# A change to a kernel

A Trainium2 kernel in Tile for eight cores. Each change is traced through the code before it is run; then its result is given, and at the end why.

## The inputs

From the reference program:

~~~python
kernel_name = 'mk_audio_tower_d1_tok_aud1d512_c5a754'
~~~

The reference program's inputs, by name, type and shape, before any split over the cores:

~~~text
x: bfloat16 [64, 80000]
L0_attn_Wk: bfloat16 [512, 32]
L0_attn_bk: bfloat16 [32]
L0_attn_Wq: bfloat16 [512, 32]
L0_attn_bq: bfloat16 [32]
L0_attn_Wv: bfloat16 [512, 512]
L0_attn_bv: bfloat16 [512]
L0_attn_set_weights: bfloat16 [4]
L0_attn_pos_freqs: bfloat16 [8]
L0_attn_Wg: bfloat16 [512, 512]
L0_attn_bg: bfloat16 [512]
L0_attn_pos_weight: bfloat16 [1]
L0_attn_Wo: bfloat16 [512, 512]
L0_attn_bo: bfloat16 [512]
L0_ffn_Wg: bfloat16 [512, 16]
L0_ffn_bg: bfloat16 [16]
L0_ffn_We: bfloat16 [16, 512, 512]
L0_ffn_be: bfloat16 [16, 512]
~~~

## The kernel

This version passes the check below. Parts that the changes do not touch are left out, as marked.

~~~python
import numpy as np
import ml_dtypes
import concourse.bass as bass
from concourse import mybir
from concourse.libnrt import PhysicalAddress, logical_to_physical_core_id, get_dma_mask_from_physical
BF = mybir.dt.bfloat16
F32 = mybir.dt.float32
U32 = mybir.dt.uint32
ACT = mybir.ActivationFunctionType
ALU = mybir.AluOpType
ENG = mybir.EngineType
PI = 3.1415925
NTOK = 157
PADT = 160
EPS = 1e-5
def input_shard_spec():
    return {"x": (("core_a", "core_b", "hbm"), None)}
def _consts():
# ... lines 19 to 29 left out
    c["dt"] = np.stack([D[0::2, :256].T, D[1::2, :256].T]).astype(np.float32).astype(bf)
    M = np.concatenate([0.5 * (Dc[:, :256] + Dc[:, 511:255:-1]), 0.5 * (Dc[:, :256] - Dc[:, 511:255:-1])], 1)
    c["dc"] = np.ascontiguousarray(M.reshape(4, 128, 4, 8, 16).transpose(3, 1, 0, 2, 4).reshape(8, 128, 256)).astype(np.float32).astype(bf)
    tp = np.arange(128)[:, None]
    tt = np.arange(PADT)[None, :]
    main = (tp <= tt).astype(np.float32)
    p = np.arange(128)
    bd = np.zeros((128, 4, 32), np.float32)
    for q in range(128):
        bd[q, q // 32, q % 32:] = 1.0
    valid = np.zeros((128, 4), np.float32)
    for q in range(128):
        if q % 32 < NTOK - 128:
            valid[q, q // 32] = 1.0
    c["cb"] = np.concatenate([np.eye(128), main, bd.reshape(128, 128), valid, np.ones((128, 1)), np.zeros((128, 3))], 1).astype(np.float32).astype(bf)
    f = np.zeros((128, 16 + 320 + 16), np.float32)
    cosrow = (p % 64) < 32
    f[:, 0] = np.where(cosrow, -1.0, 1.0)
    f[:, 1] = np.where(cosrow, -PI / 2, 0.0)
    f[:, 2] = np.where((p % 16) < 8, 0.25, 0.0)
    sidx = (p % 32) // 8
    for q in range(128):
        f[q, 3 + sidx[q]] = 1.0
        f[q, 7 + q // 32] = 1.0
    f[:, 11] = -0.5
    f[:, 12] = 0.5
    f[:, 16:176] = np.arange(PADT)[None, :]
    f[:, 176:336] = 1.0 / np.sqrt((np.arange(PADT)[None, :] + 1.0) * 8.0)
    f[:, 336:352] = np.arange(16)[None, :]
    c["cf"] = f
    c["dbar"] = dbar.astype(np.float32)[None, :].astype(bf)
    return c
def kernel(tc, ins, outs):
    nc = tc.nc
    out = outs[0]
    x = ins["x"]
    P = {k[3:]: v for k, v in ins.items() if k.startswith("L0_")}
    C = {k: nc.inline_tensor(v, name="c_" + k) for k, v in _consts().items()}
    V, S, G, T = nc.vector, nc.scalar, nc.gpsimd, nc.tensor
# ... lines 69 to 75 stand in the diff
            return psp.tile([128, 512], F32, name=name, tag="P", bufs=5)
        def pst():
# ... lines 78 to 84 stand in the diff
            e.dma_start(out=xg[g][:, 0:4, :], in_=x[4 * g:4 * g + 4, 0:65536].rearrange("b (p f) -> p b f", f=512))
            for j in range(4):
                e2.dma_start(out=xg[g][32 * j:32 * j + 28, 4, :],
                             in_=x[4 * g + j, 65536:156 * 512].rearrange("(p f) -> p f", f=512))
            e2.dma_start(out=xg[g][28:128:32, 4, 0:128], in_=x[4 * g:4 * g + 4, 156 * 512:80000])
        cb = cst.tile([128, 424], BF, name="cb")
        cf = cst.tile([128, 352], F32, name="cf")
# ... lines 92 to 104 stand in the diff
        nc.sync.dma_start(out=dc[:].rearrange("p k m -> p (k m)"), in_=C["dc"][bass.ds(pid, 1), :, :].rearrange("e p m -> p (e m)"))
        nc.sync.dma_start(out=wkq[:, :, 0:32], in_=wr(P["attn_Wk"]))
# ... lines 107 to 134 stand in the diff
        maskm = cb[:, 128:288]
        maskbd = cb[:, 288:416]
        validt = cb[:, 416:420]
        ones = cb[:, 420:421]
        def exp_neg(dst, z, shape, nm):
            th = wrk.tile(shape, F32, name=nm + "th")
            S.activation(th[:], z, ACT.Tanh, scale=0.5)
            dn = wrk.tile(shape, F32, name=nm + "dn")
            V.tensor_scalar(dn[:], th[:], -1.0, 1.0, ALU.mult, ALU.add)
            V.reciprocal(dn[:], dn[:])
            V.scalar_tensor_tensor(dst, th[:], 1.0, dn[:], ALU.add, ALU.mult)
        bkq = cst.tile([128, 1], F32, name="bkq")
        bg2 = cst.tile([128, 4], F32, name="bg2")
        swf = cst.tile([128, 4], F32, name="swf")
        swm = cst.tile([128, 1], F32, name="swm")
        swe = cst.tile([128, 4], F32, name="swe")
        sws = cst.tile([128, 1], F32, name="sws")
        wsel = cst.tile([128, 1], F32, name="wsel")
        wsj = cst.tile([128, 4], F32, name="wsj")
        wn = cst.tile([128, 160], BF, name="wn")
        cs = cst.tile([128, 1], F32, name="cs")
        csh = cst.tile([128, 1], F32, name="csh")
        def prep0():
            V.tensor_copy(bkq[:], bcol[:, 0:1])
            V.tensor_scalar(bg2[:], bgc[:], 0.5, None, ALU.mult)
            V.tensor_copy(swf[:], sw[:])
            V.reduce_max(swm[:], swf[:], axis=mybir.AxisListType.X)
            V.tensor_scalar(swf[:], swf[:], swm[:], None, ALU.subtract)
            exp_neg(swe[:], swf[:], [128, 4], "sw")
            V.reduce_sum(sws[:], swe[:], axis=mybir.AxisListType.X)
            V.reciprocal(sws[:], sws[:])
            V.tensor_tensor(wsj[:], swe[:], cf[:, 3:7], ALU.mult)
            V.reduce_sum(wsel[:], wsj[:], axis=mybir.AxisListType.X)
            V.tensor_scalar(wsel[:], wsel[:], sws[:], 0.5, ALU.mult, ALU.mult)
            V.tensor_scalar(wn[:], cf[:, 176:336], wsel[:], None, ALU.mult)
# ... lines 170 to 177 stand in the diff
        fg = fgt[:, :, :]
        def fw():
            pk_ = ps("pfk")
            for k in range(4):
                T.matmul(pk_[0:64, 0:64], lhsT=dc[:, k, :], rhs=wkq[:, k, :], start=(k == 0), stop=(k == 3))
            V.tensor_copy(fsl[:, 0:128].rearrange("p (a b n) -> p a b n", a=2, b=2),
                          pk_[0:64, 0:64].rearrange("p (a n) -> p a n", a=2)[:, :, None, :].to_broadcast([64, 2, 2, 32]))
            for n, w in ((128, wv), (640, wg)):
                pp = ps("pf")
# ... lines 187 to 202 stand in the diff
        atl = [cst.tile([128, 2, 4, 32], BF, name=f"atl{g}") for g in range(2)]
        def prep():
            frf = cst.tile([128, 1], F32, name="frf")
            V.tensor_copy(frf[64:80, :], fr[64:80, :])
            pf = cst.tile([128, 160], F32, name="pf")
            pr = cst.tile([128, 160], F32, name="pr")
            h = slice(64, 80)
            V.tensor_scalar(pf[h, :], cf[h, 16:176], frf[h, :], cf[h, 2:3], ALU.mult, ALU.add)
            V.tensor_scalar(pr[h, :], pf[h, :], 12582912.0, None, ALU.add)
            V.tensor_scalar(pr[h, :], pr[h, :], 12582912.0, None, ALU.subtract)
            V.tensor_tensor(pf[h, :], pf[h, :], pr[h, :], ALU.subtract)
            pk = cst.tile([128, 160], BF, name="pk")
            S.activation(pk[h, :], pf[h, :], ACT.Sin, scale=2 * PI)
            pq = cst.tile([128, 160], BF, name="pq")
            V.scalar_tensor_tensor(pq[h, :], pk[h, :], cs[h, :], cf[h, 176:336], ALU.mult, ALU.mult)
            pqn = cst.tile([128, 160], BF, name="pqn")
            V.scalar_tensor_tensor(pqn[h, :], pk[h, :], csh[h, :], cf[h, 176:336], ALU.mult, ALU.mult)
            for g in range(2):
                V.tensor_copy(kT[g][h, :, :], pk[h, None, :].to_broadcast([16, 4, 160]))
                V.tensor_copy(qT[g][h, :, :], pqn[h, None, :].to_broadcast([16, 4, 160]))
            pa = ps("pa")
            T.matmul(pa[:, 0:160], lhsT=pk[h, 0:128], rhs=pq[h, :], start=True, stop=True)
            pb = ps("pb")
            pkt = cst.tile([128, 4, 32], BF, name="pkt")
            V.tensor_copy(pkt[h, :, :], pk[h, None, 128:160].to_broadcast([16, 4, 32]))
            T.matmul(pb[:, 0:128], lhsT=pkt[h, :, :].rearrange("p a b -> p (a b)"),
                     rhs=pq[h, None, 128:160].to_broadcast([16, 4, 32]), start=True, stop=True)
            for g in range(2):
                G.tensor_copy(amat[1][:, 4, :], amat[0][:, 4, :]) if g else V.tensor_tensor(amat[g][:, 4, :], pa[:, 0:160], maskm, ALU.mult)
                G.tensor_copy(atl[1][:, 1, :, :], atl[0][:, 1, :, :]) if g else V.tensor_tensor(atl[g][:, 1, :, :].rearrange("p a b -> p (a b)"), pb[:, 0:128], maskbd, ALU.mult)
# ... lines 233 to 240 stand in the diff
        idx = two([128, 4, 8], "idx", U32)
# ... lines 242 to 262 stand in the diff
            V.tensor_tensor(var, mu, mu, ALU.mult)
            V.scalar_tensor_tensor(var, ssq, 1.0 / 512, var, ALU.mult, ALU.subtract)
            V.tensor_scalar(var, var, EPS, None, ALU.add)
# ... lines 266 to 272 stand in the diff
            S.activation(j1[:], xg[g][:, i, :], ACT.Square, accum_out=ssq1[g][:, i:i + 1])
        def mean1(g, i):
            j2 = wrk.tile([128, 512], BF, name="junkv", bufs=1)
            V.scalar_tensor_tensor(j2[:], xg[g][:, i, :], 1.0, dbar[:], ALU.mult, ALU.mult, accum_out=mu1[g][:, i:i + 1])
        def fold(E, g, i, m):
            E.tensor_tensor(uvs[g][:, i, 256 * m:256 * m + 256], xg[g][:, i, 0:256], xg[g][:, i, 511:255:-1],
                            ALU.subtract if m else ALU.add)
        def r1calc(g):
            var = wrk.tile([128, 5], F32, name="var1")
            rstd(var[:], ssq1[g][:], mu1[g][:], r1[g][:], 5)
            return var
        def s1calc(g, var):
            V.tensor_tensor(s1[g][:], var[:], r1[g][:], ALU.mult)
# ... lines 286 to 292 stand in the diff
            for c in range(4):
                T.transpose(pt[:, c, :], xss[g, i][:, 128 * c:128 * c + 128], ident)
            f = S.copy if E is S else E.tensor_copy
            if i < 4:
                f(xT[g][:, :, i, 0:128], pt[:])
            else:
                f(xTt[g][:], pt[:])
        def trt(g):
            G.tensor_copy(xT[g][:, :, :, 128:160], xTt[g][:].rearrange("p c (j t) -> p c j t", j=4))
        def kq(g, u):
            pk_ = ps("pkq")
            o = pk_[:, 0:320]
            for c in range(4):
                T.matmul(o, lhsT=fkq[:, c, :], rhs=xT[g][:, c, 2 * u:2 * u + 2, :], start=(c == 0), stop=(c == 3))
            t = wrk.tile([128, 320], F32, name="tkq")
            S.activation(t[:], o, ACT.Tanh, bias=bkq[:])
            V.scalar_tensor_tensor(t[:], t[:], cf[:, 0:1], t[:], ALU.mult, ALU.max)
            S.activation(kT[g][0:64, 2 * u:2 * u + 2, :], t[0:64, :].rearrange("p (b t) -> p b t", b=2), ACT.Sin,
                         scale=PI, bias=cf[0:64, 1:2])
            q = wrk.tile([128, 2, 160], BF, name="qraw")
            S.activation(q[64:128, :, :], t[64:128, :].rearrange("p (b t) -> p b t", b=2), ACT.Sin,
                         scale=PI, bias=cf[64:128, 1:2])
            V.tensor_tensor(qT[g][0:64, 2 * u:2 * u + 2, :], q[64:128, :, :],
                            wn[64:128, None, :].to_broadcast([64, 2, 160]), ALU.mult)
        def vval(g, i):
            if vv[g] is None:
                alloc(vv, g, "vv")
            pp = ps("pv")
            for c in range(4):
                T.matmul(pp[:], lhsT=tok(xT[g], xTt[g], c, i), rhs=fv[:, c, :], start=(c == 0), stop=(c == 3))
            V.tensor_tensor(vv[g][:, i, :], pp[:], bv[:], ALU.add)
        def gt(g, u, d):
            if th[g] is None:
                alloc(th, g, "th", (128, 4, 4, 160))
            pp = ps("pg")
            for c in range(4):
                T.matmul(pp[:, 0:320], lhsT=fg[:, c, 128 * d:128 * d + 128], rhs=xT[g][:, c, 2 * u:2 * u + 2, :],
                         start=(c == 0), stop=(c == 3))
            S.activation(th[g][:, d, 2 * u:2 * u + 2, :], pp[:, 0:320].rearrange("p (b t) -> p b t", b=2), ACT.Tanh,
                         scale=0.5, bias=bg2[:, d:d + 1])
        def am(g, u):
            pp = ps("pA")
            for b in range(2):
                T.matmul(pp[:, 160 * b:160 * b + 160], lhsT=kT[g][0:80, 2 * u + b, 0:128], rhs=qT[g][0:80, 2 * u + b, :],
                         start=(b == 0), stop=(b == 1), skip_group_check=True)
            V.tensor_tensor(amat[g][:, 2 * u:2 * u + 2, :], pp[:, 0:320].rearrange("p (b t) -> p b t", b=2),
                            maskm[:, None, :].to_broadcast([128, 2, 160]), ALU.mult)
        def amt(g):
            pp = ps("pAt")
            G.tensor_copy(kTt[g][0:80, :, :], kT[g][0:80, :, 128:160])
            T.matmul(pp[:, 0:128], lhsT=kTt[g][0:80, :, :].rearrange("p a b -> p (a b)"), rhs=qT[g][0:80, :, 128:160], start=True, stop=True)
            V.tensor_tensor(atl[g][:, 0, :, :].rearrange("p a b -> p (a b)"), pp[:, 0:128], maskbd, ALU.mult)
        def hs(g, i):
            if base[g] is None:
                alloc(base, g, "base")
            pp = ps("ph")
            for e in range(2):
# ... lines 350 to 356 stand in the diff
        bss = {}
        def hsb(g, i):
            G.tensor_tensor(base[g][:, i, :], bss[g, i][:], bo[:], ALU.add)
        def av(g, u, d):
            if tg[g] is None:
                alloc(tg, g, "tg", (128, 4, 4, 160))
            pp = pst2()
            dsl = slice(128 * d, 128 * d + 128)
            for b in range(2):
                j = 2 * u + b
                T.matmul(pp[:, b, 0:320], lhsT=vv[g][:, j, dsl], rhs=amat[g][:, j:5:4 - j, :], start=True, stop=False,
                         skip_group_check=True)
                T.matmul(pp[:, b, 0:320].rearrange("p (s t) -> p s t", s=2)[:, :, 128:160],
                         lhsT=vv[g][:, 4, dsl], rhs=atl[g][:, :, j, :], start=False, stop=True, skip_group_check=True)
            tm = wrk.tile([128, 2, 160], F32, name="tm")
            V.scalar_tensor_tensor(tm[:], th[g][:, d, 2 * u:2 * u + 2, :], 1.0, pp[:, :, 0:160], ALU.add, ALU.mult)
            V.tensor_tensor(tg[g][:, d, 2 * u:2 * u + 2, :], tm[:], pp[:, :, 160:320], ALU.add)
            G.tensor_copy(tgt[g][:, d, 64 * u:64 * u + 64].rearrange("p (j t) -> p j t", j=2), tg[g][:, d, 2 * u:2 * u + 2, 128:160])
        def rows(g, u):
            return slice(0, 128) if g == 0 else slice(64 * u, 64 * u + 64)
# ... lines 377 to 382 stand in the diff
                k = (1, 2, 4, 5)[i]
                for d in range(4):
                    T.matmul(pp[:], lhsT=tg[g][:, d, i, 0:128], rhs=wo[:, d, :], start=(d == 0), stop=(d == 3))
            else:
                q = rows(g, u)
                k = 3 * u
                for d in range(4):
# ... lines 390 to 424 stand in the diff
            V.tensor_copy(mh[:], pm[:, 0:8])
            V.tensor_tensor(ml[:], pm[:, 0:8], mh[:], ALU.subtract)
            pl = ps("pl")
            n = 0
            for j in range(2):
                for m in (mh, ml):
                    for c in range(4):
                        T.matmul(pl[:, 16 * j:16 * j + 16], lhsT=m[:, 2 * c + j:2 * c + j + 1].to_broadcast([128, 128]),
# ... lines 433 to 439 stand in the diff
                V.max(mx[:, j, :], lg[:, j, :])
                V.max_index(idx[g][:, j0 + j, :], mx[:, j, :], lg[:, j, :])
                iv = nc.sync.value_load(idx[g][0:1, j0 + j, 0:1], min_val=0, max_val=15)
# ... lines 443 to 467 stand in the diff
            pp = ps("py")
# ... lines 469 to 488 stand in the diff
                r = arm.logical % 8
                root = arm.logical - r
                rootp = logical_to_physical_core_id(root, arm.node_id_4, trn_type="TRN2")
                pa_ = PhysicalAddress.from_phys(rootp, node_id=arm.node_id_4)
                m = get_dma_mask_from_physical(arm.pa.phys, rootp)
                if r:
                    for g, i, u in lst:
                        q = slice(0, 128) if i < 4 else rows(g, u)
                        cc.remote_dma(land[g, i, u][q, r - 1, :], ot[g][q, i, :], remote_sem=cc.sems[lst0.index((g, i, u))], pid=pa_.pnc,
                                      routing_id=pa_.rid, dma_engine_mask=m)
                else:
                    tot = 0
                    for k in range(1, 8):
                        ph = logical_to_physical_core_id(root + k, arm.node_id_4, trn_type="TRN2")
                        tot += bin(get_dma_mask_from_physical(ph, rootp)).count("1")
                    cc.wait_entry_barrier(synchronizes=[land[ch][:] for ch in lst0])
                    for g, i, u in lst:
                        js = range(4) if g == 0 else range(2 * u, 2 * u + 2)
                        if i < 4:
                            nc.sync.dma_start(out=ov[4 * g + i, 0:128, 0, :], in_=ot[g][:, i, :])
                        else:
                            for j in js:
                                nc.sync.dma_start(out=ov[4 * g + j, 128:NTOK, 0, :], in_=ot[g][32 * j:32 * j + NTOK - 128, 4, :])
                        cc.wait_inc(cc.sems[lst0.index((g, i, u))], tot, acquire=[land[g, i, u][:]])
                        if i < 4:
                            nc.sync.dma_start(out=ov[4 * g + i, 0:128, 1:8, :], in_=land[g, i, u][:])
                        else:
                            for j in js:
                                nc.sync.dma_start(out=ov[4 * g + j, 128:NTOK, 1:8, :], in_=land[g, i, u][32 * j:32 * j + NTOK - 128, :, :])
        CH = [(0, 0, 0), (0, 1, 0), (0, 2, 0), (0, 3, 0), (0, 4, 1), (1, 0, 0), (1, 1, 0), (1, 4, 0), (1, 2, 0), (1, 3, 0), (1, 4, 1)]
        def inter(*lists):
            items = []
            for k, l in enumerate(lists):
                for n, f in enumerate(l):
                    items.append(((n + 0.5) / len(l), k, f))
            for _, _, f in sorted(items, key=lambda t: t[:2]):
# ... lines 525 to 625 stand in the diff
~~~

## The check

Each version is built for the chip and then run in the instruction-level simulator with its race detector on. The run must end, and the outputs must be finite and agree with the reference within bounds. A version can fail by a data race, a semaphore race, a deadlock, NaN or inf, wrong values, a read of memory that it has not written, or a refusal by the build. The simulator fills memory that was never written with NaN and refuses most reads of bytes that still belong to an earlier tile. Tile gives a tile its slot at its first write; tiles of one tag take their slots in the order in which the code first writes them, while other ready work may be reordered; a deadlock over slots is found when the kernel is built.

## Change 1, to the kernel above

~~~diff
--- before.py
+++ after.py
@@ -69,7 +69,7 @@
     We = P["ffn_We"]
     with tc.sbuf_pool(name="cst", bufs=1) as cst, \
          tc.sbuf_pool(name="wrk", bufs=2) as wrk, \
-         tc.sbuf_pool(name="wep", bufs=6) as wep, \
+         tc.sbuf_pool(name="wep", bufs=5) as wep, \
          tc.psum_pool(name="ps", bufs=1) as psp:
         S.preload_act_table_set("silu_and_others")
         def ps(name="ps"):
@@ -78,7 +78,7 @@
             return psp.tile([128, 4, 128], BF, name="pst", tag="A", bufs=1)
         def pst2():
             return psp.tile([128, 2, 512], F32, name="pst2", tag="T", bufs=1)
-        xg = [cst.tile([128, 5, 512], BF, name=f"xg{g}", tag="L", bufs=8) for g in range(2)]
+        xg = [cst.tile([128, 5, 512], BF, name=f"xg{g}", tag="L", bufs=10) for g in range(2)]
         for g in range(2):
             V.memset(xg[g][:, 4, :], 0.0)
         def load_x(g, e, e2):
@@ -92,13 +92,13 @@
         dbar = cst.tile([128, 512], BF, name="dbarb")
         dc = cst.tile([128, 4, 64], BF, name="dcs")
         dt = cst.tile([128, 4, 256], BF, name="dts")
-        wv = cst.tile([128, 4, 512], BF, name="wv", tag="L", bufs=8)
-        wg = cst.tile([128, 4, 512], BF, name="wg", tag="L", bufs=8)
+        wv = cst.tile([128, 4, 512], BF, name="wv", tag="L", bufs=10)
+        wg = cst.tile([128, 4, 512], BF, name="wg", tag="L", bufs=10)
         wo = cst.tile([128, 4, 512], BF, name="wo")
         wkq = cst.tile([128, 4, 64], BF, name="wkq")
         wr = lambda w: w.rearrange("(c p) d -> p c d", p=128)
         S.dma_start(out=dbar[:], in_=C["dbar"][0:1, :].to_broadcast([128, 512]))
-        load_x(0, nc.sync, S)
+        load_x(0, nc.sync, G)
         nc.sync.dma_start(out=wv[:], in_=wr(P["attn_Wv"]))
         nc.sync.dma_start(out=wg[:], in_=wr(P["attn_Wg"]))
         pid = nc.sync.partition_id()
@@ -107,28 +107,29 @@
         nc.sync.dma_start(out=wkq[:, :, 32:64], in_=wr(P["attn_Wq"]))
         nc.sync.dma_start(out=cf[:], in_=C["cf"][:, :])
         nc.sync.dma_start(out=cb[:], in_=C["cb"][:, :])
-        load_x(1, nc.sync, nc.sync)
         nc.sync.dma_start(out=dt[:], in_=C["dt"].rearrange("e (c p) k -> p (e c) k", p=128))
         def bcast(name, vec, n):
             t = cst.tile([128, n], BF, name=name)
-            G.dma_start(out=t[:], in_=vec[None, :].to_broadcast([128, n]))
+            nc.sync.dma_start(out=t[:], in_=vec[None, :].to_broadcast([128, n]))
             return t
+        bo = bcast("bo", P["attn_bo"], 512)
+        load_x(1, nc.sync, nc.sync)
         bcol = cst.tile([128, 4], BF, name="bcol")
         for i, b in enumerate(("bk", "bk", "bq", "bq")):
-            G.dma_start(out=bcol[32 * i:32 * i + 32, 0:1], in_=P["attn_" + b][:, None])
+            S.dma_start(out=bcol[32 * i:32 * i + 32, 0:1], in_=P["attn_" + b][:, None])
         bgc = cst.tile([128, 4], BF, name="bgc")
         with nc.allow_non_contiguous_dma(reason="small bias"):
-            G.dma_start(out=bgc[:], in_=P["attn_bg"].rearrange("(c p) -> p c", p=128))
+            nc.sync.dma_start(out=bgc[:], in_=P["attn_bg"].rearrange("(c p) -> p c", p=128))
         fr = cst.tile([128, 1], BF, name="fr")
         for o in (64, 72):
-            G.dma_start(out=fr[o:o + 8, :], in_=P["attn_pos_freqs"][:, None])
+            nc.sync.dma_start(out=fr[o:o + 8, :], in_=P["attn_pos_freqs"][:, None])
         bv = bcast("bv", P["attn_bv"], 512)
-        bo = bcast("bo", P["attn_bo"], 512)
         sw = bcast("sw", P["attn_set_weights"], 4)
         pw = bcast("pw", P["attn_pos_weight"], 1)
         fbg = bcast("fbg", P["ffn_bg"], 16)
         fwg = cst.tile([128, 4, 16], BF, name="fwg")
         nc.sync.dma_start(out=fwg[:], in_=wr(P["ffn_Wg"]))
+        nc.sync.dma_start(out=wo[:], in_=wr(P["attn_Wo"]))
         bea = cst.tile([16, 512], BF, name="bea")
         nc.sync.dma_start(out=bea[:], in_=P["ffn_be"][:, :])
         ident = cb[:, 0:128]
@@ -170,8 +171,8 @@
             S.activation(cs[:], pw[:], ACT.Tanh, scale=0.5)
             V.tensor_scalar(cs[:], cs[:], 0.5, 0.5, ALU.mult, ALU.add)
             V.tensor_scalar(csh[:], cs[:], -0.5, None, ALU.mult)
-        fkv = cst.tile([128, 4, 640], BF, name="fkv")
-        fgt = cst.tile([128, 4, 512], BF, name="fgt")
+        fkv = cst.tile([128, 4, 640], BF, name="fkv", tag="g5", bufs=12)
+        fgt = cst.tile([128, 4, 512], BF, name="fgt", tag="g5", bufs=12)
         fsl = cst.tile([64, 1152], BF, name="fsl")
         fkq = fkv[:, :, 0:128]
         fv = fkv[:, :, 128:640]
@@ -187,16 +188,12 @@
                 for k in range(4):
                     T.matmul(pp[0:64, :], lhsT=dc[:, k, :], rhs=w[:, k, :], start=(k == 0), stop=(k == 3))
                 S.copy(fsl[:, n:n + 512], pp[0:64, :])
-        def bcast_f():
-            parts = ((fkv, fsl[:, 0:640]), (fgt, fsl[:, 640:1152]))
-            with tc.collective(replica_groups=[list(range(8))], shared_outs=[f[:] for f, _ in parts], sems=2, alternate_barrier_sems=True) as cc:
-                for n, (dst, src) in enumerate(parts):
-                    cc.remote_dma_broadcast_einops(dst[:], src, remote_sem=cc.sems[n], repeat="R (c p) f -> S (R p) c f", sizes={"c": 4})
-                for n, (dst, src) in enumerate(parts):
-                    cc.wait_inc(cc.sems[n], 16, acquire=[dst[:]])
-        def late_loads():
-            V.tensor_copy(wo[0:1, 0, 0:1], fkv[0:1, 0, 0:1])
-            nc.sync.dma_start(out=wo[:], in_=wr(P["attn_Wo"]))
+        parts = ((fkv, fsl[:, 0:640]), (fgt, fsl[:, 640:1152]))
+        def bcast_f(cc):
+            for n, (dst, src) in enumerate(parts):
+                cc.remote_dma_broadcast_einops(dst[:], src, remote_sem=cc.sems[n], repeat="R (c p) f -> S (R p) c f", sizes={"c": 4})
+            for n, (dst, src) in enumerate(parts):
+                cc.wait_inc(cc.sems[n], 16, acquire=[dst[:]])
         kT = [cst.tile([128, 4, 160], BF, name=f"kT{g}") for g in range(2)]
         qT = [cst.tile([128, 4, 160], BF, name=f"qT{g}") for g in range(2)]
         amat = [cst.tile([128, 5, 160], BF, name=f"amat{g}") for g in range(2)]
@@ -233,8 +230,8 @@
         def two(shape, nm, dtype=BF):
             return [cst.tile(shape, dtype, name=f"{nm}{g}") for g in range(2)]
         def big(nm, n=5):
-            return [cst.tile([128, n, 512], BF, name=f"{nm}{g}", tag="g5", bufs=11) for g in range(2)]
-        xT = two([128, 4, 4, 160], "xT")
+            return [cst.tile([128, n, 512], BF, name=f"{nm}{g}", tag="g5", bufs=12) for g in range(2)]
+        xT = [cst.tile([128, 4, 4, 160], BF, name="xT0", tag="L", bufs=10), cst.tile([128, 4, 4, 160], BF, name="xT1")]
         xTt = two([128, 4, 128], "xTt")
         tgt = two([128, 4, 128], "tgt")
         kTt = two([128, 4, 32], "kTt")
@@ -242,21 +239,27 @@
         gate = two([128, 4], "gate", F32)
         gatet = two([128, 2], "gatet", F32)
         r1, s1, nm1, ssq1, mu1 = (two([128, 5], n, F32) for n in ("r1", "s1", "nm1", "ssq1", "mu1"))
-        r2, ssq2, sm2, mu2 = (two([128, 6], n, F32) for n in ("r2", "ssq2", "sm2", "mu2"))
+        r2, ssq2, sm2, sg = (two([128, 6], n, F32) for n in ("r2", "ssq2", "sm2", "sg"))
+        rb = two([128, 6], "rb")
+        rv = two([128, 4], "rv")
+        gr = two([128, 4], "gr", F32)
+        grt = two([128, 2], "grt", F32)
+        ohTt = two([16, 128], "ohTt")
         pmt = two([128, 4], "pmt", F32)
         base, vv, tg, th, h1, xn, xnT, ot = ([None, None] for _ in range(8))
         wes = [[None] * 4, [None] * 4]
+        ixf = two([128, 4], "ixf", F32)
         ohT = two([16, 4, 128], "ohT")
         land = {}
         def alloc_land(chunks):
             for ch in chunks:
-                land[ch] = cst.tile([128, 7, 512], BF, name="land%d%d%d" % ch, tag="L", bufs=8)
+                land[ch] = cst.tile([128, 7, 512], BF, name="land%d%d%d" % ch, tag="L", bufs=10)
             return [land[ch][:] for ch in chunks]
         for g in range(2):
             G.memset(ssq2[g][:], 0.0)
             G.memset(sm2[g][:], 0.0)
         def alloc(lst, g, nm, shape=(128, 5, 512)):
-            lst[g] = cst.tile(list(shape), BF, name=f"{nm}{g}", tag="g5", bufs=11)
+            lst[g] = cst.tile(list(shape), BF, name=f"{nm}{g}", tag="g5", bufs=12)
         def tok(t, tt, c, i):
             return t[:, c, i, 0:128] if i < 4 else tt[:, c, :]
         def rstd(var, ssq, mu, r, n):
@@ -266,7 +269,7 @@
             G.tensor_tensor(r, var, cf[:, 11:12].to_broadcast([128, n]), ALU.pow)
         ORD = (4, 0, 1, 2, 3)
         W4 = range(4)
-        uvs = [cst.tile([128, 5, 512], BF, name=f"uv{g}", tag="L", bufs=8) for g in range(2)]
+        uvs = [cst.tile([128, 5, 512], BF, name=f"uv{g}", tag="L", bufs=10) for g in range(2)]
         xss = {}
         def sq(g, i):
             j1 = wrk.tile([128, 512], BF, name="junka", bufs=1)
@@ -286,7 +289,7 @@
             V.tensor_scalar(s1[g][:], s1[g][:], 1.0, None, ALU.add)
             V.scalar_tensor_tensor(nm1[g][:], mu1[g][:], -1.0, r1[g][:], ALU.mult, ALU.mult)
         def scale(g, i):
-            xss[g, i] = wrk.tile([128, 512], BF, name="xs", bufs=4)
+            xss[g, i] = wrk.tile([128, 512], BF, name="xs", bufs=3)
             V.tensor_scalar(xss[g, i][:], uvs[g][:, i, :], r1[g][:, i:i + 1], None, ALU.mult)
         def tr(g, i, E):
             pt = pst()
@@ -350,7 +353,7 @@
                 for c in range(2):
                     T.matmul(pp[:, 256 * e:256 * e + 256], lhsT=tok(xT[g], xTt[g], 2 * e + c, i), rhs=dt[:, 2 * e + c, :],
                              start=(e == 0 and c == 0), stop=(c == 1), skip_group_check=True)
-            bs = wrk.tile([128, 512], BF, name="bs", bufs=4)
+            bs = wrk.tile([128, 512], BF, name="bs", bufs=3)
             S.activation(bs[:].rearrange("p (k e) -> p e k", e=2), pp[:].rearrange("p (e k) -> p e k", e=2), ACT.Identity,
                          scale=s1[g][:, i:i + 1], bias=nm1[g][:, i:i + 1])
             bss[g, i] = bs
@@ -377,6 +380,8 @@
         def wout(g, i, u=0):
             if h1[g] is None:
                 alloc(h1, g, "h1")
+                alloc(xn, g, "xn")
+                alloc(xnT, g, "xnT", (128, 5, 4, 128))
             pp = ps("po")
             if i < 4:
                 q = slice(0, 128)
@@ -390,35 +395,37 @@
                     T.matmul(pp[q, :], lhsT=tgt[g][:, d, q], rhs=wo[:, d, :], start=(d == 0), stop=(d == 3),
                              tile_position=(0, q.start))
             V.scalar_tensor_tensor(h1[g][q, i, :], pp[q, :], 1.0, base[g][q, i, :], ALU.mult, ALU.add, accum_out=sm2[g][q, k:k + 1])
+            V.tensor_scalar(xn[g][q, i, :], h1[g][q, i, :], 512.0, sm2[g][q, k:k + 1], ALU.mult, ALU.subtract)
             j1 = wrk.tile([128, 512], BF, name="junka", bufs=1)
-            S.activation(j1[q, :], h1[g][q, i, :], ACT.Square, accum_out=ssq2[g][q, k:k + 1])
+            S.activation(j1[q, :], xn[g][q, i, :], ACT.Square, scale=1.0 / 512, accum_out=ssq2[g][q, k:k + 1])
+        def t2(g, i, u=0):
+            q = slice(0, 128) if i < 4 else rows(g, u)
+            pt = pst()
+            for c in range(4):
+                T.transpose(pt[:, c, q], xn[g][q, i, 128 * c:128 * c + 128], ident[q, q])
+            S.copy(xnT[g][:, i, :, q], pt[:, :, q])
         def stats2(g, u):
             sl = slice(3 * u, 3 * u + 3)
-            V.tensor_scalar(mu2[g][:, sl], sm2[g][:, sl], 1.0 / 512, None, ALU.mult)
-            var = wrk.tile([128, 6], F32, name="var2")
-            rstd(var[:, sl], ssq2[g][:, sl], mu2[g][:, sl], r2[g][:, sl], 3)
-        def t2(g, i, u=0):
-            if xn[g] is None:
-                alloc(xn, g, "xn")
-                alloc(xnT, g, "xnT", (128, 5, 4, 128))
-            q, k = (slice(0, 128), (1, 2, 4, 5)[i]) if i < 4 else (rows(g, u), 3 * u)
-            V.tensor_scalar(xn[g][q, i, :], h1[g][q, i, :], mu2[g][q, k:k + 1], r2[g][q, k:k + 1], ALU.subtract, ALU.mult)
-            pt = pst()
-            for c in range(4):
-                T.transpose(pt[:, c, q], xn[g][q, i, 128 * c:128 * c + 128], ident[q, q])
-            S.copy(xnT[g][:, i, :, q], pt[:, :, q])
+            va = wrk.tile([128, 6], F32, name="var2")
+            G.tensor_scalar(va[:, sl], ssq2[g][:, sl], 1.0 / 512, EPS, ALU.mult, ALU.add)
+            G.tensor_tensor(r2[g][:, sl], va[:, sl], cf[:, 11:12].to_broadcast([128, 3]), ALU.pow)
+            G.tensor_copy(rb[g][:, sl], r2[g][:, sl])
+            if g or not u:
+                js = slice(0, 4) if g == 0 else slice(2 * u, 2 * u + 2)
+                G.tensor_scalar(rv[g][:, js], validt[:, js], r2[g][:, 3 * u:3 * u + 1], None, ALU.mult)
+            V.scalar_tensor_tensor(sg[g][:, sl], va[:, sl], 512.0, r2[g][:, sl], ALU.mult, ALU.mult)
         def logits(g, u):
             pm = ps("pm")
             j0 = 2 * u
             q = rows(g, u)
             for c in range(4):
                 csl = slice(128 * c, 128 * c + 128)
-                T.matmul(pm[:, 2 * c:2 * c + 2], lhsT=xn[g][q, 4, csl], rhs=validt[q, j0:j0 + 2], start=(c == 0), stop=False,
+                T.matmul(pm[:, 2 * c:2 * c + 2], lhsT=xn[g][q, 4, csl], rhs=rv[g][q, j0:j0 + 2], start=(c == 0), stop=False,
                          skip_group_check=True)
             for j in range(2):
                 for c in range(4):
                     csl = slice(128 * c, 128 * c + 128)
-                    T.matmul(pm[:, 2 * c + j:2 * c + j + 1], lhsT=xn[g][:, j0 + j, csl], rhs=ones, start=False,
+                    T.matmul(pm[:, 2 * c + j:2 * c + j + 1], lhsT=xn[g][:, j0 + j, csl], rhs=rb[g][:, 3 * u + 1 + j:3 * u + 2 + j], start=False,
                              stop=(j == 1 and c == 3), skip_group_check=True)
             mh = wrk.tile([128, 8], BF, name="mh")
             ml = wrk.tile([128, 8], BF, name="ml")
@@ -433,7 +440,7 @@
                                  rhs=fwg[:, c, :], start=(n == 0), stop=(n == 15), skip_group_check=True)
                         n += 1
             lg = wrk.tile([128, 2, 16], F32, name="lg")
-            V.scalar_tensor_tensor(lg[:], pl[:, 0:32].rearrange("p (a b) -> p a b", a=2), 1.0 / NTOK,
+            V.scalar_tensor_tensor(lg[:], pl[:, 0:32].rearrange("p (a b) -> p a b", a=2), 1.0 / (512 * NTOK),
                                    fbg[:, None, :].to_broadcast([128, 2, 16]), ALU.mult, ALU.add)
             mx = wrk.tile([128, 2, 8], F32, name="mx")
             for j in range(2):
@@ -443,25 +450,43 @@
                 w = wep.tile([128, 4, 512], BF, name="we")
                 nc.sync.dma_start(out=w[:], in_=We[bass.ds(iv, 1), :, :].rearrange("e (c p) d -> p (e c) d", p=128))
                 wes[g][j0 + j] = w
-            ixf = wrk.tile([128, 2, 1], F32, name="ixf")
-            V.tensor_copy(ixf[:], idx[g][:, j0:j0 + 2, 0:1])
-            oh = wrk.tile([128, 2, 16], BF, name="oh")
-            V.tensor_tensor(oh[:], cf[:, None, 336:352].to_broadcast([128, 2, 16]), ixf[:].to_broadcast([128, 2, 16]), ALU.is_equal)
+            tail = g == 1 or u == 1
+            nt = 3 if tail else 2
+            ixs = ixf[g]
+            V.tensor_copy(ixs[:, j0:j0 + 2, None], idx[g][:, j0:j0 + 2, 0:1])
+            i3 = wrk.tile([128, 3], F32, name="i3")
+            G.tensor_copy(i3[:, 0:2], ixs[:, j0:j0 + 2])
+            js = slice(0, 4) if g == 0 else slice(j0, j0 + 2)
+            if tail:
+                gj = wrk.tile([128, 4], F32, name="gj")
+                V.tensor_tensor(gj[:, js], ixs[:, js], cf[:, 7 + js.start:7 + js.stop], ALU.mult)
+                V.reduce_sum(i3[:, 2:3], gj[:, js], axis=mybir.AxisListType.X)
+            oh = wrk.tile([128, 3, 16], BF, name="oh")
+            V.tensor_tensor(oh[:, 0:nt, :], cf[:, None, 336:352].to_broadcast([128, nt, 16]),
+                            i3[:, 0:nt, None].to_broadcast([128, nt, 16]), ALU.is_equal)
+            V.tensor_tensor(oh[:, 0:2, :], oh[:, 0:2, :], sg[g][:, 3 * u + 1:3 * u + 3, None].to_broadcast([128, 2, 16]), ALU.mult)
+            kt = 3 * u if g else 0
+            if tail:
+                V.tensor_scalar(oh[:, 2, :], oh[:, 2, :], sg[g][:, kt:kt + 1], None, ALU.mult)
             po = pst()
-            for j in range(2):
+            for j in range(nt):
                 T.transpose(po[0:16, j, :], oh[:, j, :], ident)
             S.copy(ohT[g][:, j0:j0 + 2, :], po[0:16, 0:2, :])
+            if tail:
+                p = rows(g, u)
+                S.copy(ohTt[g][:, p], po[0:16, 2, p])
             V.tensor_tensor(lg[:], lg[:], mx[:, :, 0:1].to_broadcast([128, 2, 16]), ALU.subtract)
             ex = wrk.tile([128, 2, 16], F32, name="ex")
             exp_neg(ex[:], lg[:], [128, 2, 16], "eg")
             gs = gate[g][:, j0:j0 + 2]
             V.reduce_sum(gs, ex[:], axis=mybir.AxisListType.X)
             V.reciprocal(gs, gs)
-            js = slice(0, 4) if g == 0 else slice(j0, j0 + 2)
-            if g or u:
+            V.scalar_tensor_tensor(gr[g][:, j0:j0 + 2], gs, 1.0 / 512, r2[g][:, 3 * u + 1:3 * u + 3], ALU.mult, ALU.mult)
+            if tail:
                 gj = wrk.tile([128, 4], F32, name="gj")
                 V.tensor_tensor(gj[:, js], gate[g][:, js], cf[:, 7 + js.start:7 + js.stop], ALU.mult)
                 V.reduce_sum(gatet[g][:, u:u + 1], gj[:, js], axis=mybir.AxisListType.X)
+                V.scalar_tensor_tensor(grt[g][:, u:u + 1], gatet[g][:, u:u + 1], 1.0 / 512, r2[g][:, kt:kt + 1], ALU.mult, ALU.mult)
         def ff(g, j):
             if ot[g] is None:
                 alloc(ot, g, "ot")
@@ -469,20 +494,18 @@
             for c in range(4):
                 T.matmul(pp[:], lhsT=xnT[g][:, j, c, :], rhs=wes[g][j][:, c, :], start=(c == 0), stop=False)
             T.matmul(pp[:], lhsT=ohT[g][:, j, :], rhs=bea[:], start=False, stop=True)
-            V.scalar_tensor_tensor(ot[g][:, j, :], pp[:], gate[g][:, j:j + 1], h1[g][:, j, :], ALU.mult, ALU.add)
+            V.scalar_tensor_tensor(ot[g][:, j, :], pp[:], gr[g][:, j:j + 1], h1[g][:, j, :], ALU.mult, ALU.add)
         def fft(g, u=1):
             js = range(4) if g == 0 else range(2 * u, 2 * u + 2)
             p = rows(g, u)
             pp = ps("pyt")
-            for c in range(5):
+            for c in range(4):
                 for j in js:
                     q = slice(32 * j, 32 * j + 32)
-                    if c < 4:
-                        T.matmul(pp[q, :], lhsT=xnT[g][:, 4, c, q], rhs=wes[g][j][:, c, :], start=(c == 0), stop=False,
-                                 tile_position=(0, 32 * j))
-                    else:
-                        T.matmul(pp[q, :], lhsT=ohT[g][:, j, q], rhs=bea[:], start=False, stop=True, tile_position=(0, 32 * j))
-            V.scalar_tensor_tensor(ot[g][p, 4, :], pp[p, :], gatet[g][p, u:u + 1], h1[g][p, 4, :], ALU.mult, ALU.add)
+                    T.matmul(pp[q, :], lhsT=xnT[g][:, 4, c, q], rhs=wes[g][j][:, c, :], start=(c == 0), stop=False,
+                             tile_position=(0, 32 * j), skip_group_check=True)
+            T.matmul(pp[p, :], lhsT=ohTt[g][:, p], rhs=bea[:], start=False, stop=True, tile_position=(0, p.start), skip_group_check=True)
+            V.scalar_tensor_tensor(ot[g][p, 4, :], pp[p, :], grt[g][p, u:u + 1], h1[g][p, 4, :], ALU.mult, ALU.add)
         ov = out.rearrange("(r b) t d -> b t r d", b=8)
         def send(cc, lst0, lst):
             for arm in tc.SwitchCoreId([ENG.Pool, ENG.SP], n=128):
@@ -525,101 +548,90 @@
                 f[0](*f[1:])
         MAIN = range(4)
         with tc.manual_schedule(engines={ENG.DVE, ENG.Activation, ENG.Pool}):
-            for i in (0, 1, 2, 3, 4):
-                sq(0, i)
-                fold(V, 0, i, 0)
-                fold(G, 0, i, 1)
-            for i in (0, 1, 2, 3, 4):
-                mean1(0, i)
-            v0 = r1calc(0)
-            fw()
+            with tc.collective(replica_groups=[list(range(8))], shared_outs=[f[:] for f, _ in parts], sems=2, alternate_barrier_sems=True) as cc:
+                for i in MAIN:
+                    sq(0, i)
+                    fold(V, 0, i, 0)
+                    fold(G, 0, i, 1)
+                for i in MAIN:
+                    mean1(0, i)
+                sq(0, 4)
+                fold(V, 0, 4, 0)
+                fold(G, 0, 4, 1)
+                mean1(0, 4)
+                v0 = r1calc(0)
+                fw()
+                bcast_f(cc)
             for i in ORD:
                 scale(0, i)
             s1calc(0, v0)
-            bcast_f()
             tr(0, 4, V)
             trt(0)
             for i in MAIN:
-                fold(V, 1, i, 0)
-                fold(G, 1, i, 1)
-                tr(0, i, S)
-            for i in MAIN:
-                mean1(1, i)
-                sq(1, i)
+                tr(0, i, S if i % 2 else V)
+            for i in ORD:
                 hs(0, i)
-            fold(V, 1, 4, 0)
-            fold(G, 1, 4, 1)
-            mean1(1, 4)
-            sq(1, 4)
-            hsb(0, 0)
-            hs(0, 4)
-            v1 = r1calc(1)
-            prep0()
-            for i in ORD:
-                scale(1, i)
-            s1calc(1, v1)
-            tr(1, 4, V)
-            trt(1)
-            for i in MAIN:
-                tr(1, i, S if i % 2 else V)
-            for i in (1, 2, 3, 4):
                 hsb(0, i)
-        late_loads()
+        prep0()
         prep()
+        for i in MAIN:
+            sq(1, i)
+            fold(V, 1, i, 0)
+            fold(G, 1, i, 1)
+            mean1(1, i)
+        sq(1, 4)
+        fold(V, 1, 4, 0)
+        fold(G, 1, 4, 1)
+        mean1(1, 4)
+        v1 = r1calc(1)
         for u in range(2):
             kq(0, u)
         inter([(vval, 0, i) for i in ORD], [(am, 0, 0), (am, 0, 1), (amt, 0)])
+        for i in ORD:
+            scale(1, i)
+            tr(1, i, S if i % 2 else V)
+            if i == 4:
+                trt(1)
+        s1calc(1, v1)
         inter([(gt, 0, u, d) for u in range(2) for d in W4])
         inter([(av, 0, u, d) for u in range(2) for d in W4],
               [(kq, 1, u) for u in range(2)] + [(gt, 1, u, d) for u in range(2) for d in W4])
-        wout(0, 4)
-        wout(0, 0)
-        wout(0, 1)
-        stats2(0, 0)
-        wout(0, 2)
-        wout(0, 3)
-        stats2(0, 1)
+        HP = tc.high_priority
+        def chain(g, u, tiles):
+            for i in tiles:
+                wout(g, i, u)
+            stats2(g, u)
+        def lg_(g, u, tiles):
+            for i in tiles:
+                t2(g, i, u)
+            with HP(offset=200):
+                logits(g, u)
+        chain(0, 0, (4, 0, 1))
+        chain(0, 1, (2, 3))
         inter([(am, 1, 0), (am, 1, 1), (amt, 1)])
         inter([(vval, 1, i) for i in ORD])
-        with tc.manual_schedule(engines={ENG.SP}):
-            t2(0, 4)
-            t2(0, 0)
-            t2(0, 1)
-            logits(0, 0)
-            t2(0, 2)
-            t2(0, 3)
-            logits(0, 1)
-            A = CH[0:8]
-            B = CH[8:11]
-            with tc.collective(replica_groups=[list(range(8))], shared_outs=alloc_land(A), sems=8, alternate_barrier_sems=True) as cc:
+        with tc.manual_schedule(engines={ENG.SP, ENG.Pool}):
+            lg_(0, 0, (4, 0, 1))
+            lg_(0, 1, (2, 3))
+            with tc.collective(replica_groups=[list(range(8))], shared_outs=alloc_land(CH[0:8] + CH[8:10]), sems=11, alternate_barrier_sems=True) as cc:
+                land[1, 4, 1] = land[1, 4, 0]
                 inter([(av, 1, 0, d) for d in W4], [(hs, 1, i) for i in ORD], [(hsb, 1, i) for i in ORD])
                 ff(0, 0)
                 ff(0, 1)
-                wout(1, 4, 0)
-                wout(1, 0)
-                wout(1, 1)
-                stats2(1, 0)
-                send(cc, A, CH[0:2])
+                with HP(offset=100):
+                    chain(1, 0, (4, 0, 1))
+                send(cc, CH, CH[0:2])
                 inter([(av, 1, 1, d) for d in W4], [(ff, 0, 2), (ff, 0, 3), (fft, 0)])
-                t2(1, 4, 0)
-                t2(1, 0)
-                t2(1, 1)
-                logits(1, 0)
-                send(cc, A, CH[2:5])
-                wout(1, 4, 1)
-                wout(1, 2)
-                wout(1, 3)
-                stats2(1, 1)
+                lg_(1, 0, (4, 0, 1))
+                send(cc, CH, CH[2:5])
+                with HP(offset=100):
+                    chain(1, 1, (4, 2, 3))
+                lg_(1, 1, (4, 2, 3))
                 ff(1, 0)
                 ff(1, 1)
                 fft(1, 0)
-                t2(1, 4, 1)
-                t2(1, 2)
-                t2(1, 3)
-                logits(1, 1)
-                send(cc, A, CH[5:8])
-            with tc.collective(replica_groups=[list(range(8))], shared_outs=alloc_land(B), sems=3, alternate_barrier_sems=True) as cc:
+                send(cc, CH, CH[5:8])
                 ff(1, 2)
                 ff(1, 3)
                 fft(1, 1)
-                send(cc, B, B)
+                send(cc, CH, CH[8:11])
~~~

### Trace

**Step 1. Hunks in order.**
- `wep` goes from 6 to 5 slots. Tag `L` goes from 8 to 10 slots of 7168 B (`land` is 7·512·2).
- Input DMAs move between queues. `bo` loads earlier, and `wo` loads directly instead of through `late_loads`.
- `fkv` and `fgt` join tag `g5`, which goes from 11 to 12 slots of 5120 B.
- `bcast_f` takes a `cc` opened around the first block. `xT[0]` joins tag `L`.
- New small tiles: `sg, rb, rv, gr, grt, ohTt, ixf`. `mu2` goes.
- `xs` and `bs` in `wrk` go from 4 slots to 3.
- `wout` writes `xn` as 512·h1 − sum. `stats2`, `logits`, `ff` and `fft` move the r2 factor to later scales.
- `fft` does one bias matmul over the rows instead of one per j.
- The schedule is reordered. Two collectives (8 and 3 sems) become one with 11, and `land[1, 4, 1] = land[1, 4, 0]`.

**Step 2. `wep`, 5 slots, 8 tiles.**
`logits(0,0)` and `logits(0,1)` take four slots and `logits(1,0)` writes tiles 5 and 6. Tile 6 needs `wes[0][0]` free; its readers are `ff(0, 0)` and `fft(0)`, both coded before `lg_(1, 0, ...)`. Tiles 7 and 8 need `wes[0][1]` and `wes[0][2]`, read by the same earlier group. No cycle arises here.

**Step 3. Tag `L`, 10 slots.**
Seven tiles precede the lands: two `xg`, `wv`, `wg`, `xT0`, two `uv`. Ten lands follow, so all seven must be released. `xT0` is last read by `gt(0,...)` and `vval(0,...)`, `uv1` by `scale(1, i)`, and `wv`/`wg` by `fw`. All are coded before `alloc_land`, so the lands find slots.

**Step 4. Tag `g5`, 12 slots, 18 tiles.**
By first write: `fkv, fgt, base0, vv0, th0, tg0, th1, h1_0, xn0, vv1, xnT0`, then `base1` and `tg1`, `ot0, h1_1, xn1, xnT1, ot1`. Tile 13 can take the slot of `fkv`, whose last readers are `kq(1)` and `vval(1)`; tile 14 that of `fgt`, last read by `gt(1)`. Tiles 15 to 18 can follow `base0`, `vv0`, `th0` and `tg0`, whose readers in `wout(0)` and `av(0)` are earlier in the code. Every predecessor ends in time.

**Step 5. `xs`, 3 slots, in the manual block.**
The block is `tc.manual_schedule(engines={ENG.DVE, ENG.Activation, ENG.Pool})`, so DVE runs in the code's order. Inside it:
`for i in ORD: scale(0, i)`, then `s1calc(0, v0)`, then `tr(0, 4, V)`, `trt(0)`, and `for i in MAIN: tr(0, i, S if i % 2 else V)`.

`ORD = (4, 0, 1, 2, 3)`, and each `scale` writes a fresh `xs` with `V.tensor_scalar`. The allocations are:
- scale(0,4): slot 0.
- scale(0,0): slot 1.
- scale(0,1): slot 2.
- scale(0,2): slot 0 again, so it waits for the readers of xs(0,4).
- scale(0,3): slot 1 again, so it waits for the readers of xs(0,0).

Can the readers run while DVE is held? They are the transposes in `tr`, on the tensor engine, which this block does not put in manual order. Each `tr` starts with `pt = pst()`, and `pst` returns a tile with `tag="A", bufs=1`.

Transposes of `tr(0, 4)` take the one A slot, finish and free xs slot 0. scale(0,2) then runs. scale(0,3) now needs the transposes of `tr(0, 0)`. Those write the second `pst` tile, which needs the first released, and its reader is the evacuation of `tr(0, 4, V)`: `f = S.copy if E is S else E.tensor_copy`, so `f(xTt[g][:], pt[:])` on DVE. That copy stands after scale(0,3) in the DVE order.

The cycle is: scale(0,3) on DVE → xs slot 1 → transposes of (0,0) → A slot → DVE copy of (0,4) → behind scale(0,3) on DVE.

**Step 6. Can anything open that cycle?**
With 4 slots, as before, only the fifth `scale` of group 0 waited, and it waited on xs(0,4), whose transposes needed no second A slot. So the former count was exactly sufficient.

Could the A slots be taken in another order, letting (0,0) go ahead of (0,4)? Tiles of one tag are first written in code order, and `tr(0, 4, V)` is coded first. Could ScalarE evacuate (0,4)? The argument is `V`, so no. Neither `s1calc` nor `trt` frees anything, and they come later. The cycle has no exit on any schedule.

The second use is different: `for i in ORD: scale(1, i); tr(1, i, ...)` interleaves, so at most a few `xs` tiles are outstanding there.

**Step 7. `bs`, 3 slots.**
`hs(0, i)` is followed at once by `hsb(0, i)` on Pool. `bo` is now loaded on the SP queue before `load_x(1, ...)`. The group 1 lists pair `hs` with `hsb` in the same order, so slots recycle.

**Step 8. Shared `land[1,4,*]`.**
Would the second sender overwrite rows still being read? Chunk (1,4,0) writes `rows(1,0)` = 0:64, and chunk (1,4,1) writes 64:128. The root reads rows 32j to 32j+28 for j = 0, 1 and then j = 2, 3. The ranges are disjoint and the sems are separate (indices 7 and 10 of `CH`). How `acquire` and the repeated `synchronizes` entry are handled is not printed.

**Step 9. New arithmetic.**
`xn` = 512(h1 − mean), and its square with scale 1/512 accumulates 512·var. `va` = ssq2/512 + EPS, and `r2` is its −0.5 power. `sg` = 512·va·r2 = 512/r2. In `ff`, the one-hot times `sg` times `gr` (gate·r2/512) leaves gate·be, and `xn` times `gr` gives gate·r2·(h1 − mean). `logits` divides by 512·NTOK with r2 inside `rb` and `rv`. The algebra agrees.

For group 0, `rv` is written at u = 0 over all four j from `r2[:, 0:1]`, before `logits(0,1)` reads it. `ohTt` is written for the tail rows before `fft`. Pool reads only SBUF in the new lines, so the Trainium skill's rule that GpSimd cannot touch PSUM is kept.

**Step 10. Weighing.**
The values, operands and other tags close on the printed lines. The cycle in steps 5 and 6 holds on every schedule that keeps DVE in code order, which the manual block asks for. It is a deadlock over slots, so it should be found while building, before any run. The forecast is a deadlock at `scale(0, 3)`, caused by `xs` falling to 3 slots against one A slot.

Verdict before the run: it deadlocks (chance of passing: 5 in 100).

### Result

The version deadlocked.

~~~text
concourse.bass_interp.DeadlockException: Deadlock detected!
Tile pst_327 (needed by I-328, InstMatmult from kernel.py::297) is waiting for a slot of tag 'A' of pool 'ps' (bufs=1); all of that tag's slots are held by pst_320.
Tile xs_315 (needed by I-316, InstTensorScalarPtr from kernel.py::293) is waiting for a slot of tag 'xs' (without tag= or offset=, a tile's tag is its name) of pool 'wrk' (bufs=3); all of that tag's slots are held by xs_309, xs_311, xs_313.
If the tiles on a line above must be live at the same time, raise bufs= for their tag or give some of them another tag.
Core 0, ins I-317, InstTensorTensor from kernel.py::288 deadlocked waiting for instruction I-316, InstTensorScalarPtr from kernel.py::293 to start in instruction I-317
Core 0, ins I-318, InstTensorScalarPtr from kernel.py::289 deadlocked waiting for instruction I-317, InstTensorTensor from kernel.py::288 to complete in instruction I-318
Core 0, ins I-319, InstTensorScalarPtr from kernel.py::290 deadlocked waiting for instruction I-318, InstTensorScalarPtr from kernel.py::289 to start in instruction I-319
Core 0, ins I-325, InstTensorCopy from kernel.py::302 deadlocked waiting for instruction I-319, InstTensorScalarPtr from kernel.py::290 to start in instruction I-325
Core 0, ins I-326, InstTensorCopy from kernel.py::304 deadlocked waiting for instruction I-325, InstTensorCopy from kernel.py::302 to complete in instruction I-326
Core 0, ins I-329, InstMatmult from kernel.py::297 deadlocked waiting for instruction I-328, InstMatmult from kernel.py::297 to start in instruction I-329
Core 0, ins I-330, InstMatmult from kernel.py::297 deadlocked waiting for instruction I-329, InstMatmult from kernel.py::297 to start in instruction I-330
Core 0, ins I-331, InstMatmult from kernel.py::297 deadlocked waiting for instruction I-32
~~~

## Trying a fix

Step 5 of the trace found this fault. xs_309, xs_311 and xs_313 are its three slots; xs_315, needed by I-316, is `scale(0, 3)`. I-328 is the `tr(0, 0)` transpose lacking pst_320, which the DVE copy I-325 frees only after I-316. Pairing each `scale` with its `tr` frees both.

~~~diff
--- before.py
+++ after.py
@@ -565,9 +565,8 @@
             for i in ORD:
                 scale(0, i)
+                tr(0, i, S if i % 2 else V)
+                if i == 4:
+                    trt(0)
             s1calc(0, v0)
-            tr(0, 4, V)
-            trt(0)
-            for i in MAIN:
-                tr(0, i, S if i % 2 else V)
             for i in ORD:
                 hs(0, i)
~~~

Each reused `xs` slot now has its transposes and the preceding A-slot evacuation coded before the waiting `scale`, so the DVE order no longer closes a cycle. `ORD` and the copy engines stay the same, `s1calc` still precedes `hs`, and no tile grows. The remaining risk is a hidden fault in the merged collective, the shared `land`, the SBUF total or the rescaled values; it weighs moderately. Chance of passing: 75 in 100.

The patched version passed the check.

The run confirms the slot cycle and a build and simulation with three `xs` slots; the patched version was not run on a chip. The patch cures the fault for the check. It changes the order on DVE: later `scale` writes no longer stand ahead of the copies. `bufs=4` for `xs` would open the slot cycle too, but only if SBUF had room for another 1024 B slot; it was not run. "lacking pst_320" is inexact: I-328 needs pst_327, and pst_320 holds the slot.

## Why change 1 failed

The rule is in the message: a tile waits until a slot of its tag is free. That DVE keeps code order follows from `manual_schedule`, which lists `ENG.DVE`, and from the message's chain of waits. Before the change, with four `xs` slots, of the group 0 writes only the fifth waited, and only for the transposes of (0,4). Those use the first `A` tile and need no earlier evacuation.

On a chip. The build stops while the instructions are being ordered, so no program exists and nothing reaches a chip.

The trace in hindsight. The forecast was right, and step 5 decided it. Step 6 rightly explains why four slots had sufficed and why no other engine could evacuate (0,4).

The patched version passed with the lines behind steps 2, 3, 4, 7, 8 and 9 left alone, so for this check the merged collective, the slot counts and the rescaled values hold together; none was tested alone. Step 8 left the handling of the repeated `synchronizes` entry open, because it is not printed. The trace named no second fault, and the run showed none.

To carry over. When a tag loses a slot inside a manually ordered block, list each engine's writes and evacuations in code order, and check that no write waits on a reader that itself needs a slot freed only later on that same engine.
